# A change to a kernel

A Trainium2 kernel in Tile. Each change is traced through the code before it is run; then its result is given, and at the end why.

## The inputs

From the reference program:

~~~python
kernel_name = 'mk_prb_d1_jaxref_r8_c9dc63'
_drawn_inputs = setup_inputs
def setup_inputs(seed: int=0):
    np.random.seed(seed)
    _w = jnp.asarray
    def _L0_attn_setup():
        import jax, jax.numpy as jnp
        import numpy as np
        HEADS = 16
        SCALE = 8.0
        EPS = 1e-12
        def _l2norm(t):
            n = jnp.sqrt(jnp.sum(t * t, axis=-1, keepdims=True))
            return t / jnp.maximum(n, EPS)
        key = jax.random.key(seed)
        k0, k1, k2, k3, k4 = jax.random.split(key, 5)
        b, n, d = (1, 512, 128)
        w_scale = 1.0 / np.sqrt(d)
        return {'x': jax.random.normal(k0, (b, n, d), dtype=jnp.float32), 'Wq': jax.random.normal(k1, (d, d), dtype=jnp.float32) * w_scale, 'Wk': jax.random.normal(k2, (d, d), dtype=jnp.float32) * w_scale, 'Wv': jax.random.normal(k3, (d, d), dtype=jnp.float32) * w_scale, 'Wo': jax.random.normal(k4, (d, d), dtype=jnp.float32) * w_scale}
    _L0_attn_in = _L0_attn_setup()
    def _L0_ffn_setup():
        import jax, jax.numpy as jnp
        import numpy as np
        B, S, H, M, E, K = (4, 256, 128, 512, 8, 2)
        key = jax.random.key(seed)
        ks = jax.random.split(key, 6)
        x = jax.random.normal(ks[0], (B, S, H), dtype=jnp.float32)
        Wr = jax.random.normal(ks[1], (E, H), dtype=jnp.float32) * (1.0 / np.sqrt(H))
        W1 = jax.random.normal(ks[2], (E, M, H), dtype=jnp.float32) * np.sqrt(2.0 / (H + M))
        b1 = jax.random.normal(ks[3], (E, M), dtype=jnp.float32) * 1e-06
        W2 = jax.random.normal(ks[4], (E, H, M), dtype=jnp.float32) * np.sqrt(2.0 / (H + M))
        b2 = jax.random.normal(ks[5], (E, H), dtype=jnp.float32) * 1e-06
        return {'x': x, 'Wr': Wr, 'W1': W1, 'b1': b1, 'W2': W2, 'b2': b2}
    _L0_ffn_in = _L0_ffn_setup()
    _d = {'L0_attn_x': _L0_attn_in['x'], 'L0_attn_Wq': _L0_attn_in['Wq'], 'L0_attn_Wk': _L0_attn_in['Wk'], 'L0_attn_Wv': _L0_attn_in['Wv'], 'L0_attn_Wo': _L0_attn_in['Wo'], 'L0_ffn_Wr': _L0_ffn_in['Wr'], 'L0_ffn_W1': _L0_ffn_in['W1'], 'L0_ffn_b1': _L0_ffn_in['b1'], 'L0_ffn_W2': _L0_ffn_in['W2'], 'L0_ffn_b2': _L0_ffn_in['b2']}
    _x0 = _d['L0_attn_x']
    _d['L0_attn_x'] = jax.random.normal(jax.random.fold_in(jax.random.key(seed), 1), (16, 512, 128), dtype=_x0.dtype)
    del _x0
    return _d
def setup_inputs(seed=0):
    import zlib
    import numpy as np
    out = dict(_drawn_inputs(seed))
    spreads = {}
    factors = {}
    for name, (base, spread) in spreads.items():
        noise = np.random.default_rng([zlib.crc32(name.encode()), seed]).standard_normal(out[name].shape)
        drawn = base * np.exp(spread * noise) if base else spread * noise
        out[name] = jnp.asarray(drawn.astype(out[name].dtype))
    for name, factor in factors.items():
        out[name] = (out[name] * factor).astype(out[name].dtype)
    return out
~~~

## The kernel

This version passes the check below.

~~~python
from contextlib import ExitStack
import concourse.bass as bass
import concourse.tile as tile
from concourse import mybir
from concourse.bass import ts
from concourse.masks import make_identity
from concourse._compat import with_exitstack
F32 = mybir.dt.float32
I32 = mybir.dt.int32
AF = mybir.ActivationFunctionType
ALU = mybir.AluOpType
AX = mybir.AxisListType
PSUM = bass.MemoryType.PSUM
HEADS = 16
SCALE = 8.0
L2_EPS = 1e-12
LN_EPS = 1e-5
@with_exitstack
def attention_moe_kernel(
    ctx: ExitStack,
    tc: tile.TileContext,
    x: bass.AP,
    wq: bass.AP,
    wk: bass.AP,
    wv: bass.AP,
    wo: bass.AP,
    wrT: bass.AP,
    w1T: bass.AP,
    b1T: bass.AP,
    w2T: bass.AP,
    b2: bass.AP,
    out: bass.AP,
):
    nc = tc.nc
    B, S, D = x.shape
    E = wrT.shape[1]
    M = w1T.shape[2]
    P = 128
    NC = S // P
    NM = M // P
    DH = D // HEADS
    VW = 12
    TB = 32
    NQKV = 3 * D
    NG = 4
    GB = 4
    LAG = 2
    PAIR = 5
    PER = NG // 2 * PAIR
    T = B * S
    NT = B * NC
    BT = 2 * P
    NB = 2 * T // BT + E - 1
    NR = 3
    NFILL = -(-NB * BT // (P * NR))
    SLOTS = NFILL * P * NR
    ROW = D + 2
    FIRST = B - 3
    const = ctx.enter_context(tc.tile_pool(name="const", bufs=1))
    keep = ctx.enter_context(tc.tile_pool(name="keep", bufs=1))
    x_sb = []
    def load_x(b):
        t = keep.tile([P, NC, D], F32, tag=f"x{b}", name=f"x{b}")
        nc.sync.dma_start(t, x[b].rearrange("(c p) d -> p c d", p=P))
        x_sb.append(t)
    wall = const.tile([P, NQKV], F32, name="wall")
    wr_sb = const.tile([P, 32], F32, name="wr_sb")
    wo_sb = const.tile([P, D], F32, name="wo_sb")
    b1_sb = const.tile([P, E, NM], F32, name="b1_sb")
    nc.vector.memset(wr_sb, 0.0)
    nc.scalar.dma_start(wr_sb[:, :E], wrT)
    for n, w in enumerate((wq, wk, wv)):
        nc.scalar.dma_start(wall[:, n * D : (n + 1) * D], w)
    nc.scalar.dma_start(wo_sb, wo)
    nc.scalar.dma_start(b1_sb, b1T)
    for b in range(B):
        load_x(b)
    dram = ctx.enter_context(
        tc.tile_pool(name="dram", bufs=1, space=bass.MemoryType.DRAM)
    )
    slots = dram.tile([SLOTS, ROW], F32, name="slots")
    results = dram.tile([2 * T, D], F32, name="results")
    ident = const.tile([P, P], F32, name="ident")
    make_identity(nc, ident)
    hm4 = const.tile([P, NG, P // (NG * DH)], F32, name="hm4")
    nc.gpsimd.memset(hm4, 1.0)
    for sign, base in ((1, 0), (-1, DH - 1)):
        nc.gpsimd.affine_select(
            out=hm4,
            in_=hm4,
            compare_op=ALU.is_ge,
            fill=0.0,
            base=base,
            pattern=[[-sign * DH, NG], [-sign * NG * DH, P // (NG * DH)]],
            channel_multiplier=sign,
        )
    hmask = const.tile([P, NG], F32, name="hmask")
    nc.vector.tensor_reduce(hmask, hm4, AX.X, ALU.add)
    causal = const.tile([P, P], F32, name="causal")
    nc.gpsimd.memset(causal, 1.0)
    nc.gpsimd.affine_select(
        out=causal, in_=causal, compare_op=ALU.is_ge, fill=0.0, base=0,
        pattern=[[1, P]], channel_multiplier=-1,
    )
    tri = const.tile([P, E, E], F32, name="tri")
    nc.gpsimd.memset(tri, 1.0)
    nc.gpsimd.affine_select(
        out=tri,
        in_=tri,
        compare_op=ALU.is_gt,
        fill=0.0,
        base=0,
        pattern=[[1, E], [-1, E]],
        channel_multiplier=0,
    )
    xnT2 = [
        keep.tile([P, 2, S], F32, tag=f"xnT{b}", name=f"xnT{b}") for b in range(0, B, 2)
    ]
    xnT = [xnT2[b // 2][:, b % 2] for b in range(B)]
    wsel = keep.tile([P, 2, NT], F32, name="wsel")
    pos = keep.tile([P, 2, NT], I32, name="pos")
    bexp = keep.tile([P, NB], F32, name="bexp")
    bexp_i = keep.tile([P, NB], I32, name="bexp_i")
    bias1 = keep.tile([P, NB, NM], F32, name="bias1")
    pool = lambda name, bufs, **kw: ctx.enter_context(
        tc.tile_pool(name=name, bufs=bufs, **kw)
    )
    p1 = pool("p1", 1)
    p2 = pool("p2", 2)
    sm = pool("sm", 2)
    exp_p = pool("exp_p", 8)
    ps_sim = pool("ps_sim", 3, space=PSUM)
    ps_av = pool("ps_av", 1, space=PSUM)
    ps_m = pool("ps_m", 1, space=PSUM)
    av = ps_av.tile([P, S], F32, name="av")
    nc.vector.memset(av, 0.0)
    def misc(name):
        return ps_m.tile([P, 512], F32, tag="misc", name=name)
    vaugs = [
        p1.tile([P, NC, HEADS, VW], F32, tag=f"vaug{n}", name=f"vaug{n}") for n in range(2)
    ]
    rctx = ExitStack()
    rs = rctx.enter_context(tc.tile_pool(name="rs", bufs=1))
    rows_all = rs.tile([P, NT, ROW], F32, name="rows")
    rows = [rows_all[:, b * NC : (b + 1) * NC] for b in range(B)]
    lg = rs.tile([P, NT, E], F32, name="lg")
    sels = [rs.tile([P, NT, E], F32, tag=f"sel{k}", name=f"sel{k}") for k in range(2)]
    st = rs.tile([P, NT, 6], F32, name="st")
    rstd = rs.tile([P, NT], F32, name="rstd")
    shift = rs.tile([P, NT], F32, name="shift")
    ones = rs.tile([P, P], F32, name="ones")
    upper = rs.tile([P, P], F32, name="upper")
    count_up = rs.tile([P, NB], I32, name="count_up")
    iota_b = rs.tile([P, NB], F32, name="iota_b")
    steps_bt = rs.tile([P, T // BT], F32, name="steps_bt")
    back_e = rs.tile([P, E], F32, name="back_e")
    def scratch(name, n):
        return rs.tile([P, NB * E], F32, tag="scratch", name=name, bufs=2)[:, :n]
    def stats(b):
        for c in range(NC):
            nc.vector.bn_stats(st[:, b * NC + c], x_sb[b][:, c])
    def scales(b0, b1):
        cols = slice(b0 * NC, b1 * NC)
        n = (b1 - b0) * NC
        dif = sm.tile([P, n], F32, tag="dif", name=f"dif{b0}")
        var = sm.tile([P, n], F32, tag="var", name=f"var{b0}")
        even, odd = st[:, cols, 1], st[:, cols, 4]
        nc.vector.tensor_sub(dif, even, odd)
        nc.vector.tensor_mul(var, dif, dif)
        nc.vector.scalar_tensor_tensor(
            var, var, D / 4.0, st[:, cols, 2], ALU.mult, ALU.add
        )
        nc.vector.tensor_add(var, var, st[:, cols, 5])
        nc.vector.tensor_scalar(var, var, 1.0 / D, LN_EPS, ALU.mult, ALU.add)
        nc.scalar.activation(var, var, AF.Sqrt)
        nc.vector.reciprocal(rstd[:, cols], var)
        nc.vector.tensor_add(dif, even, odd)
        nc.vector.scalar_tensor_tensor(
            shift[:, cols], dif, -0.5, rstd[:, cols], ALU.mult, ALU.mult
        )
    def normalise(b):
        half = ps_sim.tile([P, 2, S], F32, tag="sim", name=f"xnt{b}")
        for n in range(2):
            for c in range(NC):
                i = (b + n) * NC + c
                nc.scalar.activation(
                    rows[b + n][:, c, :D], x_sb[b + n][:, c], AF.Identity,
                    bias=shift[:, i : i + 1], scale=rstd[:, i : i + 1],
                )
            for c in range(NC):
                nc.tensor.transpose(half[:, n, ts(c, P)], rows[b + n][:, c, :D], ident)
            if n or not b:
                to = xnT2[b // 2] if b else xnT[n]
                (nc.vector.tensor_copy if b % 4 else nc.scalar.copy)(
                    to, half if b else half[:, n]
                )
    def logits(b0):
        lt = misc(f"lt{b0}")
        for g in range(GB):
            nc.tensor.matmul(
                lt[32 * g : 32 * g + 32], wr_sb, xnT[b0 + g], start=True, stop=True
            )
        ltT = scratch(f"ltT{b0}", S)
        nc.vector.tensor_copy(ltT, lt)
        pt = misc(f"lg{b0}")
        for c in range(NC):
            nc.tensor.transpose(pt[:, ts(c, P)], ltT[:, ts(c, P)], ident)
        nc.vector.tensor_copy(
            lg[:, b0 * NC : (b0 + GB) * NC].rearrange("p (g c) e -> p c g e", g=GB),
            pt.rearrange("p (c g w) -> p c g w", g=GB, w=32)[:, :, :, :E],
        )
    def route():
        three = [P, NT, E]
        wide = lambda t: t.unsqueeze(2).to_broadcast(three)
        tops = [rs.tile([P, NT], F32, name=f"mx{k}") for k in range(2)]
        at = rs.tile([P, NT], F32, name="at")
        have = {}
        def per_expert(name):
            return scratch(name, NT * E).rearrange("p (n e) -> p n e", e=E)
        def best(k):
            seen = have["rest"] if k else lg
            nc.vector.tensor_reduce(tops[k], seen, AX.X, ALU.max)
            val = have["val"] = per_expert(f"val{k}")
            nc.vector.tensor_tensor(val, seen, wide(tops[k]), ALU.is_equal)
        def pick(k):
            val = have["val"]
            nc.vector.tensor_mul(val, val, back_e.unsqueeze(1).to_broadcast(three))
            nc.vector.tensor_reduce(at, val, AX.X, ALU.max)
        def mark(k):
            nc.vector.tensor_tensor(sels[k], have["val"], wide(at), ALU.is_equal)
            if not k:
                nc.vector.tensor_scalar(
                    rows_all[:, :, D + 1], at, -1.0, float(E), ALU.mult, ALU.add
                )
                rest = have["rest"] = per_expert("rest")
                nc.vector.scalar_tensor_tensor(
                    rest, sels[0], -3.0e38, lg, ALU.mult, ALU.add
                )
        def weights():
            pr = have["pr"] = per_expert("pr")
            nc.vector.tensor_sub(pr, lg, wide(tops[0]))
            nc.scalar.activation(pr, pr, AF.Exp)
            for k in range(2):
                nc.vector.tensor_sub(wsel[:, k], tops[k], tops[0])
            nc.scalar.activation(wsel, wsel, AF.Exp)
        def shares():
            sums = rs.tile([P, NT], F32, name="sums")
            each = sums.unsqueeze(1).to_broadcast([P, 2, NT])
            nc.vector.tensor_reduce(sums, have["pr"], AX.X, ALU.add)
            nc.vector.reciprocal(sums, sums)
            nc.vector.tensor_mul(wsel, wsel, each)
            nc.vector.tensor_add(sums, wsel[:, 0], wsel[:, 1])
            nc.vector.reciprocal(sums, sums)
            nc.vector.tensor_mul(wsel, wsel, each)
        picks = [lambda f=f, k=k: f(k) for k in range(2) for f in (best, pick, mark)]
        return picks, [weights, shares]
    def place():
        have = {}
        def per_expert(name, n=NT):
            return scratch(name, n * E).rearrange("p (n e) -> p n e", e=E)
        def new(name, shape):
            return rs.tile(shape, F32, tag=name, name=name)
        def count():
            both = have["both"] = per_expert("both")
            nc.vector.tensor_add(both, sels[0], sels[1])
            have["half"] = ps_sim.tile([P, 2, S], F32, tag="sim", name="before")
            cnt = have["cnt"] = new("cnt", [NT, E])
            for e in range(E):
                nc.tensor.matmul(
                    have["half"][:NT, 1, e : e + 1], both[:, :, e], ones[:, 0:1],
                    start=True, stop=True,
                )
            nc.vector.tensor_copy(cnt, have["half"][:NT, 1, :E])
        def before():
            cnt = have["cnt"]
            early = per_expert("early")[:NT]
            nc.vector.tensor_mul(
                early,
                cnt.unsqueeze(1).to_broadcast([NT, NT, E]),
                upper[:NT, :NT].unsqueeze(2).to_broadcast([NT, NT, E]),
            )
            total = misc("total")
            nc.tensor.matmul(total[:, :E], ones[:NT], cnt, start=True, stop=True)
            out = have["half"][:, 0].rearrange("p (n e) -> p n e", e=E)
            nc.tensor.matmul(out, upper, have["both"], start=True, stop=False)
            nc.tensor.matmul(out, ones[:NT], early, start=False, stop=True)
            tot = have["tot"] = new("tot", [P, E])
            nc.vector.tensor_copy(tot, total[:, :E])
        def starts():
            many = T // BT
            more = scratch("more", E * many).rearrange("p (e n) -> p e n", n=many)
            nblk, start, end = (new(n, [P, E]) for n in ("nblk", "start", "end"))
            nc.vector.tensor_tensor(
                more,
                have["tot"].unsqueeze(2).to_broadcast([P, E, many]),
                steps_bt.unsqueeze(1).to_broadcast([P, E, many]),
                ALU.is_gt,
            )
            nc.vector.tensor_reduce(nblk, more, AX.X, ALU.add)
            sq = new("sq", [P, E, E])
            nc.vector.tensor_mul(sq, tri, nblk.unsqueeze(1).to_broadcast([P, E, E]))
            nc.vector.tensor_reduce(start, sq, AX.X, ALU.add)
            nc.vector.tensor_add(end, start, nblk)
            nc.vector.tensor_single_scalar(start, start, float(BT), ALU.mult)
            have.update(start=start, end=end)
        def slot():
            have["slot"] = per_expert("slot")
            nc.vector.tensor_add(
                have["slot"],
                have["half"][:, 0].rearrange("p (n e) -> p n e", e=E),
                have["start"].unsqueeze(1).to_broadcast([P, NT, E]),
            )
        def choose(k):
            mine = per_expert(f"mine{k}")
            at = new("slot_k", [P, NT])
            nc.vector.tensor_mul(mine, have["slot"], sels[k])
            nc.vector.tensor_reduce(at, mine, AX.X, ALU.add)
            nc.vector.tensor_copy(pos[:, k], at)
            if k:
                sends.extend(
                    lambda k=k, i=i: send(k, i) for i in range(NT) for k in range(2)
                )
        def owners():
            past = per_expert("past", NB)
            nc.vector.tensor_tensor(
                past,
                iota_b.unsqueeze(2).to_broadcast([P, NB, E]),
                have["end"].unsqueeze(1).to_broadcast([P, NB, E]),
                ALU.is_ge,
            )
            nc.vector.tensor_reduce(bexp, past, AX.X, ALU.add)
            nc.vector.tensor_scalar_min(bexp, bexp, float(E - 1))
            nc.vector.tensor_copy(bexp_i, bexp)
        def bias(m):
            if not m:
                have["own"] = per_expert("own", NB)
                nc.vector.tensor_tensor(
                    have["own"],
                    bexp.unsqueeze(2).to_broadcast([P, NB, E]),
                    iota_b[:, :E].unsqueeze(1).to_broadcast([P, NB, E]),
                    ALU.is_equal,
                )
            part_m = per_expert(f"part_m{m}", NB)
            nc.vector.tensor_mul(
                part_m, have["own"],
                b1_sb[:, :, m].unsqueeze(1).to_broadcast([P, NB, E]),
            )
            nc.vector.tensor_reduce(bias1[:, :, m], part_m, AX.X, ALU.add)
        return [count, before, starts, slot, lambda: choose(0), lambda: choose(1)], [
            owners
        ] + [lambda m=m: bias(m) for m in range(NM)]
    selects, sends = [], []
    def send(k, i):
        with tc.issue_after(selects[-1].ins):
            dma = nc.gpsimd.indirect_dma_start(
                slots[:, :],
                bass.IndirectOffsetOnAxis(ap=pos[:, k, i : i + 1], axis=0),
                rows[i // NC][:, i % NC],
                None,
            )
        apart(dma, "sent")
    def apart(ins, group):
        tc.declare_no_dep(ins.ins, group=group, reason="rows of their own")
        tc.add_to_no_dep_group(group, ins.ins)
    W1, W2, W3 = P, 2 * P, 3 * P
    stages, sums_of = [], []
    for r in range(0, NG, 2):
        stages += [
            ((r, 0, 0),), ((r, 1, 0), (r, 3, W3)), ((r, 2, 0), (r + 1, 2, W2)),
            ((r + 1, 0, 0),), ((r + 1, 1, 0), (r + 1, 3, W3)),
        ]
        n = len(stages) - PAIR
        sums_of += [
            ((n, 0),), ((n + 1, 0), (n + 1, 1)), ((n + 2, 0),),
            ((n + 3, 0), (n + 2, 1)), ((n + 4, 0), (n + 4, 1)),
        ]
    live, plan = {}, {}
    PROJ = (-17, -13, -11, -9)
    def at_stage(t, step):
        plan.setdefault(t, []).append(step)
    def prep(b):
        t0 = PER * b
        s = live[b] = {}
        vaug = s["vaug"] = vaugs[b % 2]
        def proj(c):
            if not c:
                s["qkv"] = p2.tile([P, NC, NQKV], F32, tag="qkv", name=f"qkv{b}")
            pp = misc(f"proj{b}_{c}")
            for g in range(NG):
                at = slice(32 * g, 32 * g + 32)
                nc.tensor.matmul(
                    pp[at, :NQKV], xnT[b][:, ts(NG * c + g, 32)], wall,
                    start=True, stop=True,
                )
            nc.scalar.copy(s["qkv"][:, c], pp[:, :NQKV])
        heads = lambda t: t.rearrange("p c (h d) -> p c h d", d=DH)
        def squares():
            qkn = s["qkn"] = p1.tile([P, NC, 2 * D], F32, tag="qkn", name=f"qkn{b}")
            qk = s["qkv"][:, :, : 2 * D]
            nc.gpsimd.tensor_mul(qkn, qk, qk)
        def values():
            nc.gpsimd.tensor_copy(
                vaug[:, :, :, 0:DH], heads(s["qkv"][:, :, 2 * D : 3 * D])
            )
        n = NC * 2 * HEADS
        def sums():
            s["ss"] = sm.tile([P, n], F32, tag="ss", name=f"ss{b}", bufs=1)
            nc.vector.tensor_reduce(
                s["ss"].rearrange("p (c h) -> p c h", c=NC), heads(s["qkn"]), AX.X, ALU.add
            )
        def root_start():
            ss = s["ss"]
            y = s["rn"] = sm.tile([P, n], F32, tag="rn", name=f"rn{b}", bufs=1)
            nc.vector.tensor_scalar_max(ss, ss, L2_EPS * L2_EPS)
            nc.vector.tensor_scalar(
                y.bitcast(I32), ss.bitcast(I32), -0.5, float(0x5F3759DF),
                ALU.mult, ALU.add,
            )
            nc.vector.tensor_single_scalar(ss, ss, -0.5, ALU.mult)
        def root_step():
            ss, y = s["ss"], s["rn"]
            t = sm.tile([P, n], F32, tag="t", name=f"t{b}")
            nc.vector.tensor_mul(t, y, y)
            nc.vector.tensor_mul(t, t, ss)
            nc.vector.scalar_tensor_tensor(y, t, 1.5, y, ALU.add, ALU.mult)
        def scale():
            nc.vector.tensor_mul(
                heads(s["qkn"]),
                heads(s["qkv"][:, :, : 2 * D]),
                s["rn"].rearrange("p (c h) -> p c h", c=NC).unsqueeze(3).to_broadcast(
                    [P, NC, 2 * HEADS, DH]
                ),
            )
        def turn_q():
            pt = misc(f"qt{b}")
            for c in range(NC):
                nc.tensor.transpose(pt[:, ts(c, P)], s["qkn"][:, c, :D], ident)
            s["qT"] = p2.tile([P, S], F32, tag="qT", name=f"qT{b}")
            nc.vector.tensor_copy(s["qT"], pt)
        def turn_k():
            pt = misc(f"kt{b}")
            for c in range(NC):
                nc.tensor.transpose(pt[:, ts(c, P)], s["qkn"][:, c, D:], ident)
            kT = s["kT"] = p2.tile([P, NG, S], F32, tag="kT", name=f"kT{b}")
            for r in range(NG):
                if r < NG // 2:
                    nc.scalar.activation(
                        kT[:, r], pt, AF.Copy, scale=hmask[:, r : r + 1]
                    )
                else:
                    nc.vector.tensor_scalar_mul(kT[:, r], pt, hmask[:, r : r + 1])
        for c, t in enumerate(PROJ):
            at_stage(t0 + t, lambda c=c: proj(c))
        for t, step in (
            (-9, squares), (-8, values), (-8, sums), (-7, root_start), (-7, root_step),
            (-6, root_step), (-6, root_step), (-5, scale), (-4, turn_q), (-2, turn_k),
        ):
            at_stage(t0 + t, step)
    def scores(b, n):
        s = live[b]
        halves = [
            ps_sim.tile([P, 2, S], F32, tag="sim", name=f"sim{b}_{n}_{h}")
            for h in range(2)
        ]
        for r, j, col in stages[n]:
            for g in range(NG):
                group = slice(32 * g, 32 * g + 32)
                nc.tensor.matmul(
                    halves[g // 2][:, g % 2, col : col + (NC - j) * P],
                    s["kT"][group, r, ts(j, P)],
                    s["qT"][group, j * P :],
                    start=True,
                    stop=True,
                )
        exps = s[n] = []
        cols = [col for _, _, col in stages[n]]
        step = (cols[-1] - cols[0] or S) // P
        for h, half in enumerate(halves):
            ex = exp_p.tile([P, 2, S], F32, tag="ex", name=f"ex{b}_{n}_{h}")
            nc.scalar.activation(ex, half, AF.Exp, scale=SCALE)
            exps.append(ex)
        diags = [
            ex.rearrange("p h (j q) -> p h j q", q=P)[:, :, ::step] for ex in exps
        ]
        if n % PAIR in (1, 4):
            masks.append(diags)
        else:
            for diag in diags:
                one = len(cols) == 1
                if one:
                    diag = diag[:, :, 0]
                selects.append(nc.gpsimd.affine_select(
                    out=diag, in_=diag, compare_op=ALU.is_ge, fill=0.0, base=0,
                    pattern=[[0, 2], [1, P]] if one else [[0, 2], [0, 2], [1, P]],
                    channel_multiplier=-1,
                ))
    def mask(diags):
        for diag in diags:
            nc.vector.tensor_mul(
                diag, diag, causal.unsqueeze(1).unsqueeze(1).to_broadcast([P, 2, 2, P])
            )
    def weigh(b, n):
        s = live[b]
        last = n % PAIR in (2, 4)
        for i, (m, part) in enumerate(sums_of[n]):
            r, j, col = stages[m][part]
            for g in range(NG):
                nc.tensor.matmul(
                    av[32 * g : 32 * g + VW, j * P :],
                    s["vaug"][:, j, NG * g + r],
                    s[m][g // 2][:, g % 2, col : col + (NC - j) * P],
                    start=(j == 0),
                    stop=last and i == len(sums_of[n]) - 1,
                )
        if last:
            if not r:
                s["mid"] = p1.tile([P, NG, S], F32, tag="mid", name=f"mid{b}")
            nc.vector.transpose(s["mid"][:, r], av)
    NB32 = S // TB
    def finish(b):
        t0 = PER * b + PER + LAG
        s = live[b]
        cols = lambda t: t.rearrange("p r (c v) -> p r c v", v=TB)
        def divide():
            s["den"] = sm.tile([P, NG, NB32], F32, tag="den", name=f"den{b}", bufs=1)
            nc.vector.reciprocal(s["den"], cols(s["mid"])[:, :, :, DH])
        def product():
            s["o"] = p1.tile([P, NB32, NG, DH], F32, tag="o", name=f"o{b}")
            nc.vector.tensor_mul(
                s["o"],
                cols(s["mid"])[:, :, :, :DH].rearrange("p r c d -> p c r d"),
                s["den"].rearrange("p r c -> p c r").unsqueeze(3).to_broadcast(
                    [P, NB32, NG, DH]
                ),
            )
        def turn():
            s["oT"] = p1.tile([P, S], F32, tag="oT", name=f"oT{b}")
            nc.vector.transpose(s["oT"], s["o"].rearrange("p c r d -> p (c r d)"))
        def wout():
            po = misc(f"po{b}")
            for c in range(NC):
                nc.tensor.matmul(
                    po[:, ts(c, P)], s["oT"][:, ts(c, P)], wo_sb, start=True, stop=True
                )
            xb = x_sb[b].rearrange("p c d -> p (c d)")
            nc.vector.tensor_add(xb, po, xb)
            del live[b]
        for n, step in enumerate((divide, product, turn, wout)):
            at_stage(t0 - 1 + n, step)
        if b >= FIRST:
            late.append((t0 + 3, lambda: combine(b)))
    ep, late = {}, []
    def fetch(i):
        e = nc.sync.value_load(bexp_i[0:1, i : i + 1], min_val=0, max_val=E - 1)
        xg = ep["w_p"].tile([P, 2, ROW], F32, tag="xg", name=f"xg{i}")
        w1 = ep["w_p"].tile([P, M], F32, tag="w1", name=f"w1_{i}")
        w2 = ep["w_p"].tile([P, NM, D], F32, tag="w2", name=f"w2_{i}")
        bb = ep["w_p"].tile([P, D], F32, tag="bb", name=f"bb{i}")
        nc.sync.dma_start(
            xg, slots[i * BT : (i + 1) * BT].rearrange("(c p) w -> p c w", p=P)
        )
        nc.sync.dma_start(w1, w1T[:, bass.ds(e, 1)].rearrange("p a m -> p (a m)"))
        nc.sync.dma_start(w2, w2T[:, bass.ds(e, 1)].rearrange("p a m d -> p (a m) d"))
        nc.sync.dma_start(bb, b2[bass.ds(e, 1)].to_broadcast([P, D]))
        return dict(xg=xg, w1=w1, w2=w2, bb=bb)
    def turn_rows(i, s):
        pt = misc(f"xgt{i}")
        for c in range(2):
            nc.tensor.transpose(pt[:, ts(c, P)], s["xg"][:, c, :D], ident)
        s["xgT"] = ep["g_p"].tile([P, BT], F32, tag="xgT", name=f"xgT{i}")
        nc.vector.tensor_copy(s["xgT"], pt[:, :BT])
        s["to"] = ep["y_p"].tile([P, 2], I32, tag="to", name=f"to{i}")
        nc.vector.scalar_tensor_tensor(
            s["to"], s["xg"][:, :, D + 1], bexp[:, i : i + 1], s["xg"][:, :, D],
            ALU.not_equal, ALU.add,
        )
    def hidden(i, s):
        half = ps_sim.tile([P, 2, S], F32, tag="sim", name=f"ph{i}")
        ph = half.rearrange("p a (b s) -> p (a b) s", s=BT)
        for m in range(NM):
            nc.tensor.matmul(ph[:, m], s["w1"][:, ts(m, P)], s["xgT"], start=True, stop=True)
        s["gT"] = ep["g_p"].tile([P, NM, BT], F32, tag="gT", name=f"gT{i}")
        for m in range(NM):
            nc.scalar.activation(
                s["gT"][:, m], ph[:, m], AF.Gelu, bias=bias1[:, i, m : m + 1]
            )
    def mix(i, s):
        py = av.rearrange("p (c d) -> p c d", d=D)
        for c in range(2):
            for m in range(NM):
                nc.tensor.matmul(
                    py[:, c], s["gT"][:, m, ts(c, P)], s["w2"][:, m],
                    start=(m == 0), stop=(m == NM - 1),
                )
        y = ep["y_p"].tile([P, 2, D], F32, tag="y", name=f"y{i}")
        nc.vector.tensor_add(
            y, py[:, :2], s["bb"].unsqueeze(1).to_broadcast([P, 2, D])
        )
        for c in range(2):
            apart(
                nc.gpsimd.indirect_dma_start(
                    results[:, :],
                    bass.IndirectOffsetOnAxis(ap=s["to"][:, c : c + 1], axis=0),
                    y[:, c],
                    None,
                    bounds_check=2 * T - 1,
                    oob_is_err=False,
                ),
                "results",
            )
    def experts():
        for name, bufs in (("w_p", 3), ("g_p", 2), ("y_p", 6)):
            ep[name] = ctx.enter_context(tc.tile_pool(name=name, bufs=bufs))
        got = [fetch(0), fetch(1)]
        turn_rows(0, got[0])
        for i in range(NB):
            if i + 2 < NB:
                got.append(fetch(i + 2))
            hidden(i, got[i])
            if i + 1 < NB:
                turn_rows(i + 1, got[i + 1])
            if pending:
                weigh(*pending.pop(0))
            elif i:
                mix(i - 1, got[i - 1])
                got[i - 1] = None
            if i == LAG - 1:
                for n in range(LAG - 1):
                    mix(n, got[n])
        mix(NB - 1, got[NB - 1])
        late.extend((0, lambda n=n: combine(n)) for n in range(FIRST))
    brought = {}
    def bring(b):
        yt = ep["g_p"].tile([P, NC, 2, D], F32, tag="yt", name=f"yt{b}")
        nc.sync.dma_start(
            yt,
            results[2 * S * b : 2 * S * (b + 1)].rearrange(
                "(c p k) d -> p c k d", p=P, k=2
            ),
        )
        brought[b] = yt
    def combine(b):
        if not brought:
            bring(b)
        if b + 1 < B:
            bring(b + 1)
        yt = brought.pop(b)
        cols = slice(b * NC, (b + 1) * NC)
        nc.vector.tensor_mul(
            yt,
            yt,
            wsel[:, :, cols].rearrange("p k c -> p c k").unsqueeze(3).to_broadcast(
                [P, NC, 2, D]
            ),
        )
        for k in range(2):
            (nc.vector if b == B - 1 else nc.gpsimd).tensor_add(
                x_sb[b], x_sb[b], yt[:, :, k]
            )
        nc.sync.dma_start(out[b].rearrange("(c p) d -> p c d", p=P), x_sb[b])
    ctx.enter_context(
        tc.manual_schedule(engines={mybir.EngineType.PE, mybir.EngineType.SP})
    )
    nc.gpsimd.memset(ones, 1.0)
    nc.gpsimd.affine_select(
        out=upper, in_=ones, compare_op=ALU.is_gt, fill=0.0, base=0,
        pattern=[[1, P]], channel_multiplier=-1,
    )
    def counting(out, n, first, step, per_partition):
        nc.gpsimd.iota(
            count_up[:, :n], pattern=[[step, n]], base=first,
            channel_multiplier=per_partition,
        )
        nc.vector.tensor_copy(out, count_up[:, :n])
    fill = scratch("fill", NR * ROW).rearrange("p (r w) -> p r w", w=ROW)
    nc.gpsimd.memset(fill, 0.0)
    nc.gpsimd.memset(fill[:, :, D : D + 1], float(2 * T))
    for k in range(NFILL):
        nc.sync.dma_start(
            slots[k * P * NR : (k + 1) * P * NR].rearrange("(p r) w -> p r w", r=NR),
            fill,
        )
    for t in vaugs:
        nc.gpsimd.memset(t, 0.0)
        nc.gpsimd.memset(t[:, :, :, DH : DH + 1], 1.0)
    for b in range(2):
        prep(b)
    def early(t):
        for step in plan.pop(t, []):
            step()
    stats(0)
    scales(0, 1)
    stats(1)
    scales(1, 2)
    normalise(0)
    for t in range(-17, -9):
        early(t)
    for b in range(2, B, 2):
        stats(b)
        stats(b + 1)
        scales(b, b + 2)
        normalise(b)
        if b == 2:
            for t in range(-9, -3):
                early(t)
        if b == 6:
            logits(0)
            for t in range(-3, -1):
                early(t)
        if b % GB == 2 and b > 6:
            logits(b - 2)
    early(-1)
    counting(rows_all[:, :, D], NT, 0, 2 * P, 2)
    counting(iota_b, NB, 0, 1, 0)
    counting(steps_bt, T // BT, 0, BT, 0)
    counting(back_e, E, E, -1, 0)
    logits(4)
    (picks, later), (places, after) = route(), place()
    router = picks + places
    later += after
    pending, masks = [], []
    ctx.enter_context(
        tc.manual_schedule(
            engines={mybir.EngineType.DVE, mybir.EngineType.Activation}
        )
    )
    def stage(t, b, n):
        due_masks = masks[:]
        del masks[:]
        if b is not None:
            scores(b, n)
            pending.append((b, n))
            for _ in range(2 if t % PAIR == 1 else 1):
                if sends:
                    sends.pop(0)()
        for diags in due_masks:
            mask(diags)
        if b is None or len(pending) > LAG:
            weigh(*pending.pop(0))
        due(t)
    def due(t):
        for step in plan.pop(t, []):
            step()
        if router:
            router.pop(0)()
        elif later and not t % 3:
            later.pop(0)()
        if late and late[0][0] <= t and t % 2:
            late.pop(0)[1]()
    for b in range(B):
        if b + 2 < B:
            prep(b + 2)
        finish(b)
        if b == FIRST:
            while sends:
                sends.pop(0)()
            rctx.close()
            for diags in masks:
                mask(diags)
            del masks[:]
            experts()
            late.sort(key=lambda x: x[0])
        for n in range(PER):
            stage(PER * b + n, b, n)
    t = PER * B
    while pending:
        stage(t, None, None)
        t += 1
    while plan or late:
        due(t)
        t += 1
def kernel(**inputs):
    import numpy as np
    import concourse.bacc as bacc
    from concourse.bass_utils import run_bass_kernel_spmd
    P = 128
    w1 = np.asarray(inputs["L0_ffn_W1"])
    w2 = np.asarray(inputs["L0_ffn_W2"])
    b1 = np.asarray(inputs["L0_ffn_b1"])
    E, M, D = w1.shape
    laid_out = {
        "x": inputs["L0_attn_x"],
        "wq": inputs["L0_attn_Wq"],
        "wk": inputs["L0_attn_Wk"],
        "wv": inputs["L0_attn_Wv"],
        "wo": inputs["L0_attn_Wo"],
        "wrT": np.asarray(inputs["L0_ffn_Wr"]).T,
        "w1T": w1.transpose(2, 0, 1),
        "b1T": b1.reshape(E, M // P, P).transpose(2, 0, 1),
        "w2T": w2.reshape(E, D, M // P, P).transpose(3, 0, 2, 1),
        "b2": inputs["L0_ffn_b2"],
    }
    nc = bacc.Bacc("TRN2", target_bir_lowering=False, num_devices=1)
    arrays, args = {}, []
    for name, a in laid_out.items():
        a = np.ascontiguousarray(a)
        arrays[f"in_{name}_dram"] = a
        args.append(
            nc.dram_tensor(
                f"in_{name}_dram", a.shape, mybir.dt.from_np(a.dtype), kind="ExternalInput"
            ).ap()
        )
    shape = np.asarray(inputs["L0_attn_x"]).shape
    args.append(nc.dram_tensor("out_0_dram", shape, F32, kind="ExternalOutput").ap())
    with tile.TileContext(nc) as tc:
        attention_moe_kernel(tc, *args)
    r = run_bass_kernel_spmd(nc, [arrays], core_ids=[0])
    return r.results[0]["out_0_dram"]
~~~

## The check

Each version is built for the chip and then run in the instruction-level simulator with its race detector on. The run must end, and the outputs must be finite and agree with the reference within bounds. A version can fail by a data race, a semaphore race, a deadlock, NaN or inf, wrong values, a read of memory that it has not written, or a refusal by the build. The simulator fills memory that was never written with NaN and refuses most reads of bytes that still belong to an earlier tile. Tile gives a tile its slot at its first write; tiles of one tag take their slots in the order in which the code first writes them, while other ready work may be reordered; a deadlock over slots is found when the kernel is built. The race detector takes semaphore waits and drains, with what follows from them, as order. Queue order serves between TensorE's matmuls and transposes, except in the row-tile case below; on another engine it does not order a compute instruction's write after an earlier compute instruction's read, whatever the distance. It also counts as data races, when nothing orders them, two engines on one PSUM bank and 32-partition quadrant, reads included; two matmuls from different row tiles of one tiling mode into one bank and quadrant; and two Pool instructions in which different Q7 cores both read or both write the same 16 partitions, the cores being counted from each operand's start partition. A wait on an engine's compute instruction covers its earlier compute instructions. Most reads of SBUF or PSUM bytes last written under another tensor's name are refused, padding included.

## Change 1, to the kernel above

~~~diff
--- before.py
+++ after.py
@@ -349,15 +349,23 @@
         return [count, before, starts, slot, lambda: choose(0), lambda: choose(1)], [
             owners
         ] + [lambda m=m: bias(m) for m in range(NM)]
-    selects, sends = [], []
+    sends = []
+    issued = [None]
+    def on_pool(op, *args, **kw):
+        if issued[0] is None:
+            issued[0] = op(*args, **kw)
+        else:
+            with tc.issue_after(issued[0].ins):
+                issued[0] = op(*args, **kw)
+        return issued[0]
     def send(k, i):
-        with tc.issue_after(selects[-1].ins):
-            dma = nc.gpsimd.indirect_dma_start(
-                slots[:, :],
-                bass.IndirectOffsetOnAxis(ap=pos[:, k, i : i + 1], axis=0),
-                rows[i // NC][:, i % NC],
-                None,
-            )
+        dma = on_pool(
+            nc.gpsimd.indirect_dma_start,
+            slots[:, :],
+            bass.IndirectOffsetOnAxis(ap=pos[:, k, i : i + 1], axis=0),
+            rows[i // NC][:, i % NC],
+            None,
+        )
         apart(dma, "sent")
     def apart(ins, group):
         tc.declare_no_dep(ins.ins, group=group, reason="rows of their own")
@@ -375,7 +383,7 @@
             ((n + 3, 0), (n + 2, 1)), ((n + 4, 0), (n + 4, 1)),
         ]
     live, plan = {}, {}
-    PROJ = (-17, -13, -11, -9)
+    PROJ = (-18, -17, -13, -11)
     def at_stage(t, step):
         plan.setdefault(t, []).append(step)
     def prep(b):
@@ -386,21 +394,21 @@
             if not c:
                 s["qkv"] = p2.tile([P, NC, NQKV], F32, tag="qkv", name=f"qkv{b}")
             pp = misc(f"proj{b}_{c}")
-            for g in range(NG):
-                at = slice(32 * g, 32 * g + 32)
-                nc.tensor.matmul(
-                    pp[at, :NQKV], xnT[b][:, ts(NG * c + g, 32)], wall,
-                    start=True, stop=True,
-                )
+            nc.tensor.matmul(
+                pp[:, :NQKV], xnT[b][:, ts(c, P)], wall, start=True, stop=True
+            )
             nc.scalar.copy(s["qkv"][:, c], pp[:, :NQKV])
         heads = lambda t: t.rearrange("p c (h d) -> p c h d", d=DH)
-        def squares():
-            qkn = s["qkn"] = p1.tile([P, NC, 2 * D], F32, tag="qkn", name=f"qkn{b}")
-            qk = s["qkv"][:, :, : 2 * D]
-            nc.gpsimd.tensor_mul(qkn, qk, qk)
-        def values():
-            nc.gpsimd.tensor_copy(
-                vaug[:, :, :, 0:DH], heads(s["qkv"][:, :, 2 * D : 3 * D])
+        def squares(c):
+            if not c:
+                s["qkn"] = p1.tile([P, NC, 2 * D], F32, tag="qkn", name=f"qkn{b}")
+            qk = s["qkv"][:, c, : 2 * D]
+            on_pool(nc.gpsimd.tensor_mul, s["qkn"][:, c], qk, qk)
+        def values(c):
+            on_pool(
+                nc.gpsimd.tensor_copy,
+                vaug[:, c : c + 2, :, 0:DH],
+                heads(s["qkv"][:, c : c + 2, 2 * D : 3 * D]),
             )
         n = NC * 2 * HEADS
         def sums():
@@ -441,19 +449,20 @@
             pt = misc(f"kt{b}")
             for c in range(NC):
                 nc.tensor.transpose(pt[:, ts(c, P)], s["qkn"][:, c, D:], ident)
-            kT = s["kT"] = p2.tile([P, NG, S], F32, tag="kT", name=f"kT{b}")
-            for r in range(NG):
-                if r < NG // 2:
-                    nc.scalar.activation(
-                        kT[:, r], pt, AF.Copy, scale=hmask[:, r : r + 1]
-                    )
-                else:
-                    nc.vector.tensor_scalar_mul(kT[:, r], pt, hmask[:, r : r + 1])
+            s["kr"] = p1.tile([P, S], F32, tag="kr", name=f"kr{b}")
+            nc.vector.tensor_copy(s["kr"], pt)
+        def alone(r):
+            if not r:
+                s["kT"] = p2.tile([P, NG, S], F32, tag="kT", name=f"kT{b}")
+            nc.vector.tensor_scalar_mul(s["kT"][:, r], s["kr"], hmask[:, r : r + 1])
         for c, t in enumerate(PROJ):
             at_stage(t0 + t, lambda c=c: proj(c))
+            at_stage(t0 + t + 1, lambda c=c: squares(c))
         for t, step in (
-            (-9, squares), (-8, values), (-8, sums), (-7, root_start), (-7, root_step),
-            (-6, root_step), (-6, root_step), (-5, scale), (-4, turn_q), (-2, turn_k),
+            (-12, lambda: values(0)), (-10, lambda: values(2)), (-9, sums),
+            (-8, root_start), (-8, root_step), (-7, root_step), (-7, root_step),
+            (-6, scale), (-4, turn_q), (-2, turn_k), (-2, lambda: alone(0)),
+            (-1, lambda: alone(1)), (1, lambda: alone(2)), (2, lambda: alone(3)),
         ):
             at_stage(t0 + t, step)
     def scores(b, n):
@@ -489,11 +498,12 @@
                 one = len(cols) == 1
                 if one:
                     diag = diag[:, :, 0]
-                selects.append(nc.gpsimd.affine_select(
+                on_pool(
+                    nc.gpsimd.affine_select,
                     out=diag, in_=diag, compare_op=ALU.is_ge, fill=0.0, base=0,
                     pattern=[[0, 2], [1, P]] if one else [[0, 2], [0, 2], [1, P]],
                     channel_multiplier=-1,
-                ))
+                )
     def mask(diags):
         for diag in diags:
             nc.vector.tensor_mul(
@@ -693,7 +703,7 @@
     stats(1)
     scales(1, 2)
     normalise(0)
-    for t in range(-17, -9):
+    for t in range(-18, -9):
         early(t)
     for b in range(2, B, 2):
         stats(b)
@@ -728,11 +738,11 @@
         due_masks = masks[:]
         del masks[:]
         if b is not None:
-            scores(b, n)
-            pending.append((b, n))
             for _ in range(2 if t % PAIR == 1 else 1):
                 if sends:
                     sends.pop(0)()
+            scores(b, n)
+            pending.append((b, n))
         for diags in due_masks:
             mask(diags)
         if b is None or len(pending) > LAG:
~~~

### Trace

1. Hunks in order.
 - `selects` is replaced by `issued` and `on_pool`, which places each wrapped Pool instruction behind the previous wrapped one through `tc.issue_after`. `send` uses it.
 - `PROJ` becomes (-18, -17, -13, -11).
 - `proj` issues one 128-row matmul in place of four, into a `misc` bank.
 - `squares` is split into four calls, one per c; tag `qkn` stays in `p1` (bufs=1). `values` is split into two calls.
 - `turn_k` copies PSUM into a new tile `kr` (p1, [128, 512] fp32). `alone(r)` fills `kT[:, r]` on VectorE. The step times move.
 - The diagonal `affine_select` calls go through `on_pool`.
 - The early range starts at -18.
 - Sends are issued before `scores` within a stage.

2. Single projection matmul. Output is `pp[:, :384]`, 1536 B, inside one bank. Lhs is `xnT[b][:, ts(c, P)]`, [128, 128], giving token c*128+p at partition p. The old form used columns 32*(4c+g), the same tokens. K = 128 and both operands are fp32. Legal and equal.

3. Are the first writes of `xnT` ahead of `proj`? b=0 runs `proj` at -18, -17, -13, -11, after `normalise(0)`, which also fills `xnT[1]`. b=1 starts at -8, and b=2 at t=2, registered by `prep(2)` before stage 0. `prep(b+2)` runs at t=10b and its earliest key is 10b+2, so no plan key is missed. `range(-18, -9)` covers the new first key.

4. Dataflow inside one batch, t0=0: squares at -17, -16, -12, -10; values(0) at -12 reads c=0,1; values(2) at -10 reads c=2,3 after proj(3) at -11; sums at -9, root at -8 and -7, scale at -6, turn_q at -4, turn_k and then alone(0) at -2 in append order. `alone(1)` at -1 serves r=1, first read at stage 2. `alone(2)` at +1 serves stage 5, and `alone(3)` at +2 serves stage 7. Every `kT` row is written before it is read.

5. `vaugs[b % 2]` for b+2: values(0) comes at t0(b)+8 while the `weigh` calls for b run until t0(b)+11. This is a write after reads of the same tile, so Tile must wait for PE reads already recorded. At b+2, values(0) at t0(b)+8 precedes in code the weigh calls of b at t0(b)+9, +10 and +11. Do those later calls read chunks 0 and 1 of the overwritten `vaug`? The key is t0(b+2)-12 = t0(b)+8. weigh(b, 7) runs at t0(b)+9 and reads `sums_of[7]` = (7,0), j=2. weigh(b, 8) at +10 reads (8,0), stage 8 = (r+1, 0, 0): j=0, and weigh(b, 9) at +11 reads j=1. These are chunks 0 and 1. For weigh(0, 8), `values(0)` of b=2 is issued at t=8 and overwrites chunks 0 and 1 first. The old key was t0+12, after +11. In the new order, the j=0 and j=1 products for r=1 and r=3 of later heads would take batch 2's values: finite wrong numbers, if the run gets that far.

6. `qkn` has one slot. Batch b's `qkn` is read until turn_k at t0-2. Batch b+1's squares(0) sits at t0+10-17 = t0-7.
 - b=0: squares(1, 0) at -7 needs turn_k(0) at -2; no Pool product is needed by PE in between, so it resolves.
 - b=1: squares(2, 0) at t=3 needs turn_k(1) at t=8. Stage 5 issues `affine_select` through `on_pool`, behind squares(2, 0). weigh(0, 5) runs at t=7 on PE and reads those masked exps (`sums_of[5]` = (5,0)). PE is in the manual schedule, so turn_k(1) at t=8 follows it.
 Cycle: squares(2,0) → turn_k(1) → weigh(0,5) → affine_select(5) → squares(2,0). It closes on every schedule, and the build would find it if allocation reaches that point.

7. Space, bytes per partition, since `kr` adds 2048.
 - x: 16*2048 = 32768; xnT2: 8*4096 = 32768.
 - const: 1536+128+512+128+512+64+32+512+256 = 3680.
 - other keep, NB=71: 512+512+288+288+1152 = 2752.
 - p1: vaug 6144, qkn 4096, mid 8192, o 2048, oT 2048, kr 2048 = 24576.
 - p2: qkv 12288, qT 4096, kT 16384 = 32768.
 - sm: ss 512, rn 512, t 1024, den 256, dif and var 128 = 2432.
 - exp_p: 8*4096 = 32768.
 - rs: rows 33280, lg 2048, sels 4096, st 1536, rstd and shift 512, ones and upper 1024, count_up and iota_b 576, steps_bt 128, back_e 32, scratch 2*2272 = 4544, route tiles 1024, place tiles 672 = 49472.
 The four 32768 entries give 131072; plus 3680+2752+24576+2432 = 164512; plus 49472 = 213984.

8. Against the limit: the Trainium skill's SBUF page gives 224 KiB active less 16 KiB of descriptor scratch, about 208 KiB = 212992 B. The sum is 992 B over. Before the change it was 211936, which fits with 1056 spare, consistent with a passing version. All these pools are open together: `rctx.close()` comes only at b == FIRST, and `kr` is in `p1`, outside it. The later expert pools take 16944+18432+6336 = 41712, less than `rs`, so the peak is at the start.

9. PSUM: 3*2+1+1 = 8 banks, unchanged. Pool operands `squares` and `values` are SBUF only. `kr` is written by VectorE from PSUM as fp32, legal.

10. Sends ahead of `scores`: `pos` and `rows` are written before sends are filled by `choose(1)`, and `issued[0]` is set by then. Nothing fails here.

11. Ranking. Three faults were found: an SBUF total 992 B over, a slot cycle through `qkn`, and an early overwrite of `vaug`. The `rs` pool must be placed at the start, before scheduling reaches t=3 where the cycle closes, so refusal for space is expected first. The margin is small and the limit is stated approximately; if the pools did fit, the certain deadlock would be the failure.

Verdict before the run: the build refuses it (chance of passing: 2 in 100).

### Result

The version was refused by the build.

~~~text
ValueError: Not enough space for pool "rs" with 48.3125 kb per partition, max_allocated=0 in MemoryType.SB. There was 47.1875 kb per partition left
  Pool allocated at kernel.py:143
  line 816, in kernel: attention_moe_kernel(tc, *args)
~~~

## Trying a fix

Steps 7 and 8 found it: pool "rs" needs 48.3125 kb where 47.1875 kb is left, 1152 B short, and `kr` holds 2048 B. The patch lets `kr` share the `oT` slot and retimes `squares` and `values` against the faults of steps 6 and 5.

~~~diff
--- before.py
+++ after.py
@@ -450,5 +450,5 @@
             for c in range(NC):
                 nc.tensor.transpose(pt[:, ts(c, P)], s["qkn"][:, c, D:], ident)
-            s["kr"] = p1.tile([P, S], F32, tag="kr", name=f"kr{b}")
+            s["kr"] = p1.tile([P, S], F32, tag="oT", name=f"kr{b}")
             nc.vector.tensor_copy(s["kr"], pt)
         def alone(r):
@@ -458,7 +458,7 @@
         for c, t in enumerate(PROJ):
             at_stage(t0 + t, lambda c=c: proj(c))
-            at_stage(t0 + t + 1, lambda c=c: squares(c))
+            at_stage(t0 + max(t + 1, -11), lambda c=c: squares(c))
         for t, step in (
-            (-12, lambda: values(0)), (-10, lambda: values(2)), (-9, sums),
+            (-9, lambda: values(0)), (-8, lambda: values(2)), (-9, sums),
             (-8, root_start), (-8, root_step), (-7, root_step), (-7, root_step),
             (-6, scale), (-4, turn_q), (-2, turn_k), (-2, lambda: alone(0)),
~~~

With 49.1875 kb left, `rs` fits with 896 B spare. In the shared slot `kr` lives from 10b-2 to 10b+2, `oT` only at 10b+13 and 10b+14. `squares(0)` of b+1 at 10b-1 follows `turn_k(b)`; `values` of b+2 starts at 10b+11, after the last `weigh(b, 9)`. These waits then point backwards. The main risk is an `issue_after` edge between two sends of the "sent" group. Chance of passing: 80 in 100.

The patched version passed the check.

The pass confirms that the pools fit and that the `issue_after` edge between sends is accepted. The patch cures the fault for the check. It gives up part of the spreading: `squares(0)` to `squares(2)` fall into one stage, and `oT` and `kr` now wait for each other's slot. No run tested the two retimings alone, so neither is proven necessary. The patched version was not run on a chip.

## Why change 1 failed

The deciding rule, that pools open together must fit, comes from the message; the sizes come from the code. `p1` is entered on `ctx` before `rs`, and a tag of its own means a slot of its own. Before the change no `kr` existed, so `turn_k` wrote `kT` straight from PSUM and `p1` held 2048 B less. In `p1`, an SBUF pool, two tiles of one tag with `bufs=1` share one slot. Sharing is free of a slot deadlock here because in code order the last use of each tile comes before the first write of the next. The new stage times do not change the space.

On a chip. The build refuses this version, so no program exists and nothing reaches a chip.

The trace in hindsight. The verdict before the run was right. Steps 7 and 8 decided it.

Step 8, "992 B over": 1152 B. Its "1056 spare" is 896 B. The message implies 160 B less room than its sum and its rounded limit give; no printed line explains them. Its "16944" for the expert pool is 16992 with `xg` padded to 1056 B, so "41712" is 41760.

Step 5, "for r=1 and r=3": only r=3. Chunks 0 and 1 are overwritten at t0+8 before their r=3 reads, and chunk 3 at t0+10 before `weigh(b, 9)`.

The `vaug` overwrite and the `qkn` cycle of step 6 follow from the code but were not run. The patched version has neither: `values(0)` moves to -9, which is t0(b)+11 and is issued by `due` after that stage's `weigh(b, 9)`, and `squares(0)` to -11, one stage after the previous batch's `turn_k`.

To carry over. When a change adds bytes to a pool, by a tile under a new tag, a larger tile or more `bufs`, add up every pool open at the same time in padded bytes, and treat a rounded limit as uncertain by a few hundred bytes.
